# A change to a kernel

A Trainium2 kernel in Tile for eight cores. Each change is traced through the code before it is run; then its result is given, and at the end why.

## The inputs

From the reference program:

~~~python
kernel_name = 'mk_decoder_preln_d1_seqx_r4_095a4c'
~~~

The reference program's inputs, by name, type and shape, before any split over the cores:

~~~text
x: bfloat16 [4, 1024, 256]
ctx_1024: bfloat16 [4, 77, 256]
L0_attn_qkv_w: bfloat16 [768, 256]
L0_attn_qkv_b: bfloat16 [768]
L0_attn_out_w: bfloat16 [256, 256]
L0_attn_out_b: bfloat16 [256]
L0_xattn_Wq: bfloat16 [256, 256]
L0_xattn_bq: bfloat16 [256]
L0_xattn_Wk: bfloat16 [256, 256]
L0_xattn_bk: bfloat16 [256]
L0_xattn_Wv: bfloat16 [256, 256]
L0_xattn_bv: bfloat16 [256]
L0_xattn_Wo: bfloat16 [256, 256]
L0_xattn_bo: bfloat16 [256]
L0_ffn_W_router: bfloat16 [256, 8]
L0_ffn_b_router: bfloat16 [8]
L0_ffn_W1: bfloat16 [8, 256, 1024]
L0_ffn_b1: bfloat16 [8, 1024]
L0_ffn_W2: bfloat16 [8, 1024, 256]
L0_ffn_b2: bfloat16 [8, 256]
~~~

## The kernel

This version passes the check below. Parts that the changes do not touch are left out, as marked.

~~~python
import ml_dtypes
import numpy as np
import concourse.bass as bass
from concourse import mybir
from concourse.kernels.custom_comms.mesh import tile_mesh_allgather_device
from contextlib import ExitStack
BF = mybir.dt.bfloat16
F32 = mybir.dt.float32
AF = mybir.ActivationFunctionType
OP = mybir.AluOpType
AX = mybir.AxisListType
D, H, DH = 256, 16, 16
S, SQ, CTX = 1024, 512, 77
NE, FF = 8, 1024
I32 = mybir.dt.int32
ET = mybir.EngineType
PSUM = bass.MemoryType.PSUM
CHUNKS = ((0, 256), (256, 256))
def input_shard_spec():
    return {
        "x": (("core_a", "core_b"), None, None),
        "ctx_1024": (("core_a", "core_b"), None, None),
    }
# ... lines 24 to 48 left out
    dist = np.abs(il[:, None] - il[None, :]).astype(np.float32)
# ... lines 50 to 53 left out
def kernel(tc, ins, outs):
    nc = tc.nc
    ins = {k: v[:] for k, v in ins.items()}
# ... lines 57 to 65 left out
    def nosync(a, b):
        tc.add_manual_dep(a.ins, b.ins.name, mybir.DependencyInfo(mybir.DependencyClass.NoSync, mybir.DependencyReason.DATA), reason="order")
    def sync(a, b):
        tc.add_manual_dep(a.ins, b.ins.name, mybir.DependencyInfo(mybir.DependencyClass.Sync, mybir.DependencyReason.DATA), reason="order")
    with ExitStack() as es:
        cst = es.enter_context(tc.tile_pool(name="cst", bufs=1))
        wk = es.enter_context(tc.tile_pool(name="wk", bufs=2))
        pp = es.enter_context(tc.tile_pool(name="pp", bufs=6))
        pa = es.enter_context(ExitStack())
        ps2 = pa.enter_context(tc.tile_pool(name="ps2", bufs=3, space=PSUM))
        ps1 = pa.enter_context(tc.tile_pool(name="ps1", bufs=1, space=PSUM))
        late = {}
        class Te:
            chain = False
            last = None
            def _do(self, f, a, k):
                i = f(*a, **k)
                if self.chain and self.last is not None:
                    nosync(i, self.last)
                self.last = i if self.chain else None
                self.tail = i
                return i
            def matmul(self, *a, **k):
                return self._do(nc.tensor.matmul, a, k)
            def transpose(self, *a, **k):
                return self._do(nc.tensor.transpose, a, k)
        te = Te()
        class Dv:
            chain = False
            last = None
            def __getattr__(self, name):
                f = getattr(nc.vector, name)
                def g(*a, **k):
                    i = f(*a, **k)
                    if self.chain and self.last is not None:
                        nosync(i, self.last)
                    self.last = i if self.chain else None
                    return i
                return g
        dv = Dv()
        def C(shape, dt, name, tag=None):
            return cst.tile(shape, dt, name=name, tag=tag or name)
        def big(shape, dt, name):
            return ps2.tile(shape, dt, name=name, tag="sp")
        def pt(shape, dt, name):
            return ps1.tile(shape, dt, name=name, tag="ps1")
        def ac(shape, dt, name):
            return ps1.tile(shape, dt, name=name, tag="acc")
        def bv(shape, dt, name):
            return late["v"].tile(shape, dt, name=name, tag="bv")
        def bs(shape, dt, name):
            return late["v"].tile(shape, dt, name=name, tag="bs")
        def bm(shape, dt, name):
            return late["m"].tile(shape, dt, name=name, tag="bm")
        def by(shape, dt, name):
            return late["m"].tile(shape, dt, name=name, tag="by")
        flip = [0]
        def mix(shape, dt, name):
            flip[0] ^= 1
            return (pt if flip[0] else ac)(shape, dt, name)
        def order(insts):
            for a, b in zip(insts, insts[1:]):
                nosync(b, a)
            return insts[-1]
        c_tri = nc.inline_tensor(bf(np.triu(np.ones((128, 128)), 1)), name="c_tri")
        c_io = nc.inline_tensor(bf(np.tile(np.arange(1, 129), (128, 1))), name="c_io")
# ... lines 132 to 153 left out
        disti = C([128, 128], I32, "disti")
        dist = C([128, 128], F32, "dist")
        last_pool = order([
            nc.gpsimd.iota(disti[:], [[1, 128]], base=0, channel_multiplier=-1),
# ... lines 158 to 161 left out
        di = dv.scalar_tensor_tensor(dist[:], disti[:], -1.0, disti[:], OP.mult, OP.max)
        wqT = C([128, 2, H, 32], BF, "wqT")
        wkT = C([128, 2, H, 32], BF, "wkT")
        wvT = C([128, 2, H, DH], BF, "wvT")
        vaug = C([128, 8, H, 32], BF, "vaug", "share_b")
        nc.gpsimd.memset(wqT[:, :, :, 16:32], 0.0)
        nc.gpsimd.memset(wkT[:, :, :, 16:32], 0.0)
        nc.gpsimd.memset(vaug[:, :, :, 16:32], 1.0)
        mhalf = C([128, 4], F32, "mhalf")
        dv.memset(mhalf[:], -0.5)
        def rsqrt(mv, n, tag):
            y = wk.tile([128, n], F32, name=tag + "y", tag="rs_y")
            dv.tensor_scalar(y[:], mv[:, :, 1], 1e-5, None, OP.add)
            nc.gpsimd.tensor_tensor(y[:], y[:], mhalf[:, 0:n], OP.pow)
            return y
        def layernorm_steps(src, n, name, ps, norm, evac, dstT, after=None, first=None, xn=None, gap=0):
            st = wk.tile([128, n, 6], F32, name=name + "_st", tag="ln_st")
            mv = wk.tile([128, n, 2], F32, name=name + "_mv", tag="ln_mv")
            for i in range(n):
                a = dv.bn_stats(st[:, i, :], src(i))
                if after is not None:
                    nosync(a, after)
            for i in range(n):
                dv.bn_aggr(mv[:, i, :], st[:, i, :])
            rs = rsqrt(mv, n, name)
            if "s" in norm:
                nb = wk.tile([128, n], F32, name=name + "_nb", tag="ln_nb")
                dv.scalar_tensor_tensor(nb[:], mv[:, :, 0], -1.0, rs[:], OP.mult, OP.mult)
            if xn is None:
                xn = wk.tile([128, n, D], BF, name=name + "_xn", tag="ln_xn")
            last = None
            for _ in range(gap):
                yield last
            for i in range(n):
                if norm[i] == "v":
                    last = dv.tensor_scalar(xn[:, i, :], src(i), mv[:, i, 0:1], rs[:, i : i + 1], OP.subtract, OP.mult)
                else:
                    nc.scalar.activation(xn[:, i, :], src(i), AF.Identity, bias=nb[:, i : i + 1], scale=rs[:, i : i + 1])
            for _ in range(gap):
                yield last
            for j, e in enumerate(evac):
                p = ps([128, 2, 256], BF, name + "_T")
                for k in range(2):
                    i = 2 * j + k
                    for c in range(2):
                        t = te.transpose(p[:, c, 128 * k : 128 * k + 128], xn[:, i, 128 * c : 128 * c + 128], ident[:])
                        if first is not None:
                            nosync(t, first)
                (dv.tensor_copy if e == "v" else nc.scalar.copy)(dstT[:, :, 256 * j : 256 * j + 256], p[:])
                yield last
        def layernorm(*a, **k):
            for last in layernorm_steps(*a, **k):
                pass
            return last
        warm = C([128, 512], BF, "warm")
        dv.memset(warm[:], 1.0)
        def warm_up(n, after=None):
            wps = ac([128, 512], F32, "wps")
            for _ in range(n):
                m = te.matmul(wps[:], warm[:, 0:128], warm[:], start=True, stop=True)
                if after is not None:
                    nosync(m, after)
        warm_up(6)
        ex = C([128, H, 128], BF, "ex")
        def ex_heads(t):
            for h in range(4 * t, 4 * t + 4):
                nc.scalar.activation(ex[:, h, :], dist[:], AF.Exp, scale=-(0.5**h))
        ex_heads(0)
        for c in range(2):
            p = big([128, 6 * 128], BF, "wT")
            for i in range(6):
                te.transpose(p[:, 128 * i : 128 * i + 128], wqkv[:, i, 128 * c : 128 * c + 128], ident[:])
            pv = p[:].rearrange("p (h w e) -> p h w e", h=H, w=3)
            nc.scalar.copy(wqT[:, c, :, 0:16], pv[:, :, 0, :])
            nc.scalar.copy(wkT[:, c, :, 0:16], pv[:, :, 1, :])
            nc.scalar.copy(wvT[:, c], pv[:, :, 2, :])
        qcol = C([128, 4], F32, "qcol")
        vcolb = C([128, 4], BF, "vcolb")
        p = pt([128, 32], BF, "rqT")
        rqt = te.transpose(p[:], rq[0:32, :], ident[0:32, 0:32])
        nc.scalar.copy(qcol[:], p[:, 0:4])
        nc.scalar.copy(vcolb[:], p[:, 4:8])
        qT = C([128, 4, SQ], BF, "qT", "share_c")
        kT = C([128, 4, 2, 512], BF, "kT", "share_a")
        xnT = C([128, 2, S], BF, "xnT", "share_d")
        def prep_q(t, lo=0, n=512, ps=None):
            p = (ps or pt)([128, n], F32, "qp")
            for c in range(2):
                te.matmul(p[:], wqT[:, c, 4 * t : 4 * t + 4, :].rearrange("p h e -> p (h e)"), xnT[:, c, lo : lo + n], start=c == 0, stop=c == 1)
            dv.scalar_tensor_tensor(qT[:, t, lo : lo + n], p[:], qcol[:, t : t + 1], qtab[:, lo : lo + n], OP.add, OP.add)
        def prep_k(t, hf, lo=0, n=512, ps=None):
            p = (ps or pt)([128, n], F32, "kp")
            for c in range(2):
                te.matmul(p[:], wkT[:, c, 4 * t : 4 * t + 4, :].rearrange("p h e -> p (h e)"), xnT[:, c, 512 * hf + lo : 512 * hf + lo + n], start=c == 0, stop=c == 1)
            dv.scalar_tensor_tensor(kT[:, t, hf, lo : lo + n], ktab[:, hf, lo : lo + n], slope[:, t : t + 1], p[:], OP.mult, OP.add)
        def prep_v(kb, ps=None, cp=None):
            p = (ps or pt)([128, 2, 256], F32, "vp")
            for i in range(2):
                for c in range(2):
                    te.matmul(p[:, i, :], xnT[:, c, 128 * (kb + i) : 128 * (kb + i) + 128], wvT[:, c].rearrange("p h e -> p (h e)"), start=c == 0, stop=c == 1)
            (cp or dv.tensor_copy)(vaug[:, kb : kb + 2, :, 0:16], p[:].rearrange("p i (h e) -> p i h e", h=H))
        rows = C([128, 128], BF, "rows")
# ... lines 264 to 271 left out
        wrt = C([128, 2, NE], BF, "wrt")
        b2t = C([NE, D], BF, "b2t")
        tri = C([128, 128], BF, "tri")
        iota1 = C([128, 128], BF, "iota1")
# ... lines 276 to 280 left out
        zero1 = C([1, 128], BF, "zero1")
# ... lines 282 to 328 left out
        bvc = lambda c: colsb[:, 68 + c : 69 + c]
        def late_weights(pt, cp):
            wop = C([128, 2, 4, 4, 32], BF, "wop")
            nc.gpsimd.memset(wop[:], 0.0)
# ... lines 333 to 397 left out
            for c in range(2):
                te.matmul(p[:], bvc(c), xWoT[:, c, :], start=c == 0, stop=c == 1)
            dv.tensor_tensor(c2[:], p[:], bo1[:], OP.add)
            yield
            p = pt([CTX, D], F32, "vop")
            for c in range(2):
                te.matmul(p[:], ctxT[:, c, :], nT[:, c, :], start=c == 0, stop=False)
            te.matmul(p[:], ones1[:, 0:CTX], c2[:], start=False, stop=True)
            cp(vo[:], p[:])
            yield
        warm_up(7, rqt)
        ln_a = layernorm(lambda i: xt[:, i, :], 4, "ln1a", mix, "vvvv", "vs", xnT[:, :, 0:512], after=di, first=rqt)
        prep_q(0, 0, 256, pt)
        prep_k(0, 0, 0, 256, ac)
        def ln_other():
            return layernorm_steps(lambda i: xt[:, 4 + i, :], 4, "ln1b", pt, "vvvv", "vv", xnT[:, :, 512:1024], after=ln_a)
        attT = C([128, 4, SQ], BF, "attT")
        N = 32
        batches = [(0, t, 2 * hf + b) for hf in range(2) for t in range(2) for b in range(2)]
        batches += [(ch, t, b) for ch in range(2) for t in range(4) for b in range(4) if ch or t > 1]
        live = {}
        accs = {}
        oraws = {}
        def scores(n):
            ch, t, b = batches[n]
            q0 = 256 * ch
            sps = [big([128, 2, 2, 256], F32, "sp") for _ in range(2)]
            for kk in range(2):
                kb = 2 * b + kk
                for j in range(4):
                    r = 32 * j
                    te.matmul(sps[j // 2][:, j % 2, kk, :], kT[r : r + 32, t, kb // 4, 128 * (kb % 4) : 128 * (kb % 4) + 128], qT[r : r + 32, t, q0 : q0 + 256], start=True, stop=True, skip_group_check=True)
            live[n] = sps
        def exps(n):
            ch, t, b = batches[n]
            out = []
            for pr, sp in enumerate(live[n]):
                pe = pp.tile([128, 2, 2, 256], BF, name="pe")
                a = nc.scalar.activation(pe[:], sp[:], AF.Exp, scale=0.25)
                out.append(pe)
            live[n] = out
            return a
        def diagonal(n):
            ch, t, b = batches[n]
            for pr, pe in enumerate(live[n]):
                for kk in range(2):
                    o = 128 * (2 * b + kk) - 256 * ch
                    if 0 <= o < 256:
                        h0 = 4 * t + 2 * pr
                        (nc.gpsimd, dv)[pr].tensor_tensor(pe[:, :, kk, o : o + 128], pe[:, :, kk, o : o + 128], ex[:, h0 : h0 + 2, :], OP.mult)
        def pv(n):
            ch, t, b = batches[n]
            pair = ch == 0 and t < 2
            if b == 0 and (ch, t) != (0, 1):
                accs[0] = ps1.tile([128, 2, 256], F32, name="acc", tag="acc")
                if pair:
                    te.matmul(accs[0][:].rearrange("p i q -> p (i q)"), zero1[:], warm[0:1, :], start=True, stop=False, skip_group_check=True)
            acc = accs[0]
            reg = t if pair else 0
            pes = live.pop(n)
            for kk in range(2):
                kb = 2 * b + kk
                for j in range(4):
                    te.matmul(acc[32 * j : 32 * j + 32, reg, :], vaug[:, kb, 4 * t + j, :], pes[j // 2][:, j % 2, kk, :], start=kb == 0 and not pair, stop=kb == 7, skip_group_check=True)
            if b == 3:
                oraw = wk.tile([128, 256], BF, name="oraw")
                dv.tensor_copy(oraw[:], acc[:, reg, :])
                oraws[4 * ch + t] = oraw
        def dummy(n):
            for _ in range(n):
                te.matmul(accs[0][:, 1, :], warm[:, 0:128], warm[:, 0:256], start=False, stop=False, skip_group_check=True)
        def norm_a(g):
            p = pt([128, 8], F32, "lp")
            for i in range(2):
                te.matmul(p[:, 4 * i : 4 * i + 4], oraws[g][:, 128 * i : 128 * i + 128], selb[:], start=True, stop=True)
            rl = wk.tile([128, 8], F32, name="rl")
            dv.tensor_scalar(rl[:], p[:], 1e-30, 0.0, OP.subtract, OP.max)
            dv.reciprocal(rl[:], rl[:])
            rlb = wk.tile([128, 2, 4, 32], BF, name="rlb")
            dv.tensor_copy(rlb[:], rl[:].rearrange("p (n j) -> p n j", n=2).unsqueeze(3).to_broadcast([128, 2, 4, 32]))
            oraws[g] = (oraws[g], rlb)
        def norm_b(g):
            oraw, rlb = oraws.pop(g)
            p = pt([128, 256], F32, "rb")
            for i in range(2):
                te.matmul(p[:, 128 * i : 128 * i + 128], rlb[:, i].rearrange("p j e -> p (j e)"), ident[:], start=True, stop=True)
            ch, t = divmod(g, 4)
            dv.tensor_tensor(attT[:, t, 256 * ch : 256 * ch + 256], oraw[:], p[:], OP.mult)
        def attention(first, main, dum):
            te.chain = True
            scores(0)
            for n in range(N + 2):
                dv.chain = n >= 8
                if n < N:
                    a = exps(n)
                    if n == 0:
                        late_loads(a)
                if n >= 10 and n % 4 == 2:
                    norm_a(n // 4 - 1)
                if n >= 11 and n % 4 == 3 and n != 19:
                    norm_b(n // 4 - 1)
                if n == 8:
                    norm_a(0)
                if n == 9:
                    norm_b(0)
                for f in first.get(n, ()):
                    f()
                if n >= 2:
                    pv(n - 2)
                for f in main.get(n, ()):
                    f()
                if n + 1 < N:
                    dummy(dum(n))
                    scores(n + 1)
                if n < N:
                    diagonal(n)
            te.chain = dv.chain = False
            te.end = te.tail
            norm_a(7)
            norm_b(7)
        res = C([128, 4, D], F32, "res")
        class Chunk:
            pass
        def middle(k, ps, norm, gap):
            q = Chunk()
            chunks[k] = q
            t0 = 2 * k
            p = ps([128, 2, D], F32, "op")
            for i in range(2):
                tsl = slice(256 * k + 128 * i, 256 * k + 128 * i + 128)
                for t in range(4):
                    te.matmul(p[:, i, :], attT[:, t, tsl], woT[:, t].rearrange("p c o -> p (c o)"), start=t == 0, stop=False)
                te.matmul(p[:, i, :], ones1[:], outr[:], start=False, stop=True)
                dv.tensor_tensor(res[:, t0 + i, :], p[:, i, :], xt[:, t0 + i, :], OP.add)
                if gap and i == 0:
                    yield
            xn2T = C([128, 2, 256], BF, "xn2T%d" % k)
            yield from layernorm_steps(lambda i: res[:, t0 + i, :], 2, "ln2", ps, norm, "v", xn2T[:], gap=gap)
            p = ps([128, 2, CTX], F32, "xs")
            for i in range(2):
                tsl = slice(128 * i, 128 * i + 128)
                for c in range(2):
                    te.matmul(p[:, i, :], xn2T[:, c, tsl], gT[:, c, :], start=c == 0, stop=False)
                te.matmul(p[:, i, :], ones1[:, 0:128], kbr[:], start=False, stop=True)
            nm = wk.tile([128, 2], F32, name="nm")
            dv.tensor_reduce(nm[:], p[:], AX.X, OP.max)
            dv.tensor_scalar(nm[:], nm[:], -1.0 / 16, None, OP.mult)
            px = wk.tile([128, 2, CTX], BF, name="px")
            ls = wk.tile([128, 2], F32, name="ls")
            for i in range(2):
                nc.scalar.activation(px[:, i, :], p[:, i, :], AF.Exp, bias=nm[:, i : i + 1], scale=1.0 / 16, accum_out=ls[:, i : i + 1])
            for _ in range(gap):
                yield
            dv.reciprocal(ls[:], ls[:])
            for i in range(2):
                dv.tensor_scalar(px[:, i, :], px[:, i, :], ls[:, i : i + 1], None, OP.mult)
            for _ in range(gap):
                yield
            p = ps([CTX, 2, 128], BF, "pxT")
            for i in range(2):
                te.transpose(p[:, i, :], px[:, i, :], ident[:])
            pxT = wk.tile([CTX, 2, 128], BF, name="pxTs")
            dv.tensor_copy(pxT[:], p[:])
            yield
            p = ps([128, 2, D], F32, "xo")
            for i in range(2):
                for c in range(2):
                    te.matmul(p[:, i, :], xn2T[:, c, 128 * i : 128 * i + 128], xWoT[:, c, :], start=c == 0, stop=False)
                te.matmul(p[:, i, :], pxT[:, i, :], vo[:], start=False, stop=True)
                dv.tensor_tensor(res[:, t0 + i, :], p[:, i, :], res[:, t0 + i, :], OP.add)
                if gap and i == 0:
                    yield
            xn3 = C([128, 2, D], BF, "xn3%d" % k)
            xn3T = C([128, 2, 256], BF, "xn3T%d" % k)
            yield from layernorm_steps(lambda i: res[:, t0 + i, :], 2, "ln3", ps, norm, "v", xn3T[:], xn=xn3, gap=gap)
            q.xn3 = xn3
            p = ps([128, 2, NE], F32, "lg")
            for i in range(2):
                for c in range(2):
                    te.matmul(p[:, i, :], xn3T[:, c, 128 * i : 128 * i + 128], wrt[:, c, :], start=c == 0, stop=c == 1)
            lg = wk.tile([128, 2, NE], F32, name="lgs")
            dv.tensor_tensor(lg[:], p[:], brb[:].unsqueeze(1).to_broadcast([128, 2, NE]), OP.add)
            m8 = wk.tile([128, 2, 8], F32, name="m8")
            sel = wk.tile([128, 2, NE], BF, name="sel")
            for i in range(2):
                dv.max(m8[:, i, :], lg[:, i, :])
            dv.tensor_tensor(sel[:], lg[:], m8[:, :, 1:2].to_broadcast([128, 2, NE]), OP.is_ge)
            for _ in range(gap):
                yield
            p = ps([128, 2, 2, NE], F32, "pos")
            te.matmul(p[:, 0].rearrange("p i e -> p (i e)"), tri[:], sel[:].rearrange("p i e -> p (i e)"), start=True, stop=True)
            te.matmul(p[0:1, 1].rearrange("p i e -> p (i e)"), onesc[:], sel[:].rearrange("p i e -> p (i e)"), start=True, stop=True)
            s1 = C([128, 2, NE], F32, "s1%d" % k)
            dv.scalar_tensor_tensor(s1[:], p[:, 0], 1.0, sel[:], OP.add, OP.mult)
            cf = wk.tile([1, 2, NE], F32, name="cf")
            q.cnt = C([1, NE], I32, "cnt%d" % k)
            dv.tensor_copy(cf[:], p[0:1, 1])
            dv.tensor_tensor(cf[:, 0], cf[:, 0], cf[:, 1], OP.max)
            dv.tensor_scalar(q.cnt[:], cf[:, 0], 1.0, 128.0, OP.max, OP.min)
            q.d = C([128, 2, NE, 128], BF, "d%d" % k, ("d0", "share_d")[k])
            nm = wk.tile([128, 2], F32, name="nm2")
            ee = wk.tile([128, 2, NE], F32, name="ee")
            s2 = wk.tile([128, 2], F32, name="s2")
            wm = wk.tile([128, 2, NE], F32, name="wm")
            wmb = wk.tile([128, 2, NE], BF, name="wmb")
            dv.tensor_scalar(nm[:], m8[:, :, 0], -1.0, None, OP.mult)
            for i in range(2):
                nc.scalar.activation(ee[:, i, :], lg[:, i, :], AF.Exp, bias=nm[:, i : i + 1])
            for _ in range(gap):
                yield
            for h in range(4):
                for e in range(2 * h, 2 * h + 2):
                    for i in range(2):
                        dv.tensor_scalar(q.d[:, i, e, :], iota1[:], s1[:, i, e : e + 1], None, OP.is_equal)
                yield
            for i in range(2):
                dv.scalar_tensor_tensor(wm[:, i, :], lg[:, i, :], m8[:, i, 1:2], ee[:, i, :], OP.is_ge, OP.mult, accum_out=s2[:, i : i + 1])
            dv.reciprocal(s2[:], s2[:])
            for i in range(2):
                dv.tensor_scalar(wm[:, i, :], wm[:, i, :], s2[:, i : i + 1], None, OP.mult)
            dv.tensor_copy(wmb[:], wm[:])
# ... lines 619 to 621 left out
            for i in range(2):
                te.transpose(p[:, i, :], wmb[:, i, :], ident[:])
            q.wmT = C([NE, 2, 128], BF, "wmT%d" % k)
            dv.tensor_copy(q.wmT[:], p[:])
            yield
            p = ps([128, NE, 2], F32, "wsl")
            for e in range(NE):
                for i in range(2):
                    te.matmul(p[:, e, i : i + 1], q.d[:, i, e, :], wmb[:, i, e : e + 1], start=True, stop=True, skip_group_check=True)
            q.ws = C([128, NE, 2], F32, "ws%d" % k)
            dv.tensor_copy(q.ws[:], p[:])
            yield
            q.p = C([128, NE, 2, 128], BF, "p%d" % k, ("p0", "share_c")[k])
            for h in range(4):
                p = ps([128, 2, 2, 128], BF, "pT")
                for e in range(2):
                    for i in range(2):
                        te.transpose(p[:, e, i, :], q.d[:, i, 2 * h + e, :], ident[:])
                (nc.scalar.copy if norm != "vv" and h % 2 else dv.tensor_copy)(q.p[:, 2 * h : 2 * h + 2], p[:])
                yield
        def shapes(q, k):
            ld, ns = nc.values_load_multi_w_load_instructions(q.cnt[:], engines=[ET.PE, ET.DVE, ET.Activation], min_val=1, max_val=128, skip_runtime_bounds_check_because="clamped to 1..128 when computed")
            if k == 0:
                for i in ld:
                    nosync(i, te.end)
            q.reg = {}
            for eng, pat in ((nc.tensor, [(128, 1)]), (nc.vector, [(128, 4)]), (nc.scalar, [(128, 4)])):
                one, two, four, wide = (eng.to_reg(v) for v in (1, 2, 4, 128))
                pat = [(wide, four)]
                for e in range(0, NE, 2):
                    rs, sh = [], []
                    for d in range(2):
                        a = eng.shape_register(16 * k + 2 * (e + d))
                        b = eng.shape_register(16 * k + 2 * (e + d) + 1)
                        rs += [a, b]
                        sh += [[(one, ns[e + d]), (wide, two)], [(one, ns[e + d])] + ([] if eng is nc.tensor else pat)]
                        q.reg[eng, e + d] = [a, b]
                    m = eng.move_shape(rs, sh)
                    for d in range(2):
                        q.reg[eng, e + d].append(m)
        def mmx(q, e, which, out, lhsT, rhs, start, stop):
            r = q.reg[nc.tensor, e]
            i = te.matmul(out.shape_from_register(r[which]), lhsT, rhs.shape_from_register(r[which]), start=start, stop=stop, skip_group_check=True)
            nosync(i, r[2])
        def evx(q, e, which, eng, out, src, bias=None):
            r = q.reg[eng, e]
            o, s = out.shape_from_register(r[which]), src.shape_from_register(r[which])
            if bias is None:
                i = eng.tensor_copy(o, s) if eng is nc.vector else eng.activation(o, s, AF.Copy)
            elif eng is nc.vector:
                i = eng.tensor_scalar(o, s, bias, 0.0, OP.add, OP.max)
            else:
                i = eng.activation(o, s, AF.Relu, bias=bias)
            nosync(i, r[2])
        def experts(k):
            q = chunks[k]
            shapes(q, k)
            xgs = {}
            xn3 = q.xn3
            yacc = by([128, 2, D], F32, "ya")
            te.matmul(yacc[:].rearrange("p i d -> p (i d)"), zero1[:], warm[0:1, :], start=True, stop=False, skip_group_check=True)
            for i in range(2):
                te.matmul(yacc[:, i, :], q.wmT[:, i, :], b2t[:], start=False, stop=False, skip_group_check=True)
            hTs, yps = {}, {}
            def gath(e):
                p = (bv, bs)[e % 2]([128, 2, 2, 128], F32, "gp")
                for c in range(2):
                    for i in range(2):
                        mmx(q, e, 1, p[:, c, i, :], xn3[:, i, 128 * c : 128 * c + 128], q.d[:, i, e, :], True, True)
                xgs[e] = wk.tile([128, 2, 2, 128], BF, name="xg", bufs=4)
                evx(q, e, 1, (nc.vector, nc.scalar)[e % 2], xgs[e][:].rearrange("p c i s -> p (c i) s"), p[:].rearrange("p c i s -> p (c i) s"))
            def up(e, h):
                if h == 0:
                    hTs[e] = [wk.tile([128, 4, 2, 128], BF, name="hT" + n, bufs=2) for n in "vs"]
                for w, ps in enumerate((bv, bs)):
                    p = ps([128, 2, 2, 128], F32, "hp")
                    for f in range(2):
                        for c in range(2):
                            fo = 128 * (4 * h + 2 * w + f)
                            mmx(q, e, 0, p[:, f], w1[:, e, c, fo : fo + 128], xgs[e][:, c], c == 0, c == 1)
                    for f in range(2):
                        evx(q, e, 0, (nc.vector, nc.scalar)[w], hTs[e][w][:, 2 * h + f], p[:, f], b1c(e, 4 * h + 2 * w + f))
            def down(e):
                p = bv([128, 2, 2, 128], F32, "yp")
                hT = hTs.pop(e)
                for d in range(2):
                    for f in range(8):
                        mmx(q, e, 0, p[:, d], w2[:, e, f, 128 * d : 128 * d + 128], hT[f // 2 % 2][:, 2 * (f // 4) + f % 2], f == 0, f == 7)
                evx(q, e, 1, nc.vector, yTs[e % 2][:].rearrange("p d i s -> p (d i) s"), p[:].rearrange("p d i s -> p (d i) s"))
            def turn(e):
                yps[e] = []
                for i in range(2):
                    p = (bv, bs)[i]([128, D], BF, "yt")
                    for d in range(2):
                        te.transpose(p[:, 128 * d : 128 * d + 128], yTs[e % 2][:, d, i, :], ident[:])
                    y = wk.tile([128, D], BF, name="ys%d" % i, bufs=3)
                    yps[e].append(y)
                    if i == 0:
                        dv.tensor_scalar(y[:], p[:], q.ws[:, e, 0:1], None, OP.mult)
                    else:
                        nc.scalar.activation(y[:], p[:], AF.Copy, scale=q.ws[:, e, 1:2])
            def back(e):
                y = yps.pop(e)
                for i in range(2):
                    te.matmul(yacc[:, i, :], q.p[:, e, i, :], y[i][:], start=False, stop=e == NE - 1, skip_group_check=True)
            gath(0)
            gath(1)
            yield
            for s in range(NE + 3):
# ... lines 731 to 737 left out
                if 1 <= s <= NE:
                    down(s - 1)
                    yield
                if 2 <= s <= NE + 1:
                    turn(s - 2)
                    yield
                if 3 <= s:
                    back(s - 3)
            q.mine = C([128, 2, D], BF, "mine%d" % k)
            dv.tensor_tensor(q.mine[:], yacc[:], res[:, 2 * k : 2 * k + 2, :], OP.add)
        def gather(k):
            q = chunks[k]
            every = C([128, 8, 2 * D], BF, "every%d" % k, ("share_a", "share_b")[k])
            tile_mesh_allgather_device(tc, every[:], q.mine[:].rearrange("p i d -> p (i d)"), "R p f -> S p R f", replica_groups=[list(range(8))])
            o = out.rearrange("(r t p) d -> p r t d", r=8, p=128)
            for r in range(8):
                eng = (nc.sync, nc.scalar)[r % 2 * k]
                eng.dma_start(o[:, r, 2 * k : 2 * k + 2, :], every[:, r, :].rearrange("p (t d) -> p t d", t=2))
        chunks = {}
        def pull(g, n):
            for _ in range(n):
                if next(g, "end") == "end":
                    return False
            return True
        lw = late_weights(pt, dv.tensor_copy)
        ga = middle(0, pt, "vv", 1)
        lno = ln_other()
        first, main = {}, {}
        def at(n, where, f, *a):
            where.setdefault(n, []).append(lambda: f(*a))
        at(0, first, prep_k, 0, 0, 256, 256, pt)
        at(0, main, prep_q, 1, 0, 256, ac)
        at(1, first, prep_k, 1, 0)
        at(1, main, prep_v, 0, ac)
        at(1, main, pull, lno, 1)
        at(1, main, ex_heads, 1)
        at(2, first, prep_v, 2)
        at(2, main, pull, lno, 1)
        at(3, main, prep_k, 0, 1)
        at(4, first, prep_v, 4)
# ... lines 778 to 787 left out
        for n, t in ((13, 0), (17, 1), (20, 2), (25, 3)):
            at(n, first if n in (13, 17) else main, prep_q, t, 256, 256)
        for n, where in ((11, main), (12, first), (12, main), (13, main), (14, first), (14, main), (15, first), (15, main), (16, first), (16, main), (17, main), (18, main)):
            at(n, where, pull, lw, 1)
        at(19, first, norm_b, 3)
        for n, where in ((19, main), (20, first), (21, first), (21, main), (22, main), (23, main), (24, first), (24, main), (25, first), (26, first), (26, main), (27, main), (28, first), (28, main), (29, first), (29, main), (30, first), (30, main), (31, main)):
            at(n, where, pull, ga, 1)
        attention(first, main, lambda n: 0 if n < 10 else 1 if n in (19, 20, 24, 25) else 4)
        pull(ga, 999)
        pa.close()
        late["v"] = es.enter_context(tc.tile_pool(name="psv", bufs=3, space=PSUM, reuse_waits="tile"))
        late["m"] = es.enter_context(tc.tile_pool(name="psm", bufs=1, space=PSUM, reuse_waits="tile"))
        gb = middle(1, bm, "vs", 0)
        pull(gb, 999)
        pull(experts(0), 999)
        gather(0)
        pull(experts(1), 999)
        gather(1)
~~~

## The check

Each version is built for the chip and then run in the instruction-level simulator with its race detector on. The run must end, and the outputs must be finite and agree with the reference within bounds. A version can fail by a data race, a semaphore race, a deadlock, NaN or inf, wrong values, a read of memory that it has not written, or a refusal by the build. The simulator fills memory that was never written with NaN and refuses most reads of bytes that still belong to an earlier tile. Tile gives a tile its slot at its first write; tiles of one tag take their slots in the order in which the code first writes them, while other ready work may be reordered; a deadlock over slots is found when the kernel is built.

## Change 1, to the kernel above

~~~diff
--- before.py
+++ after.py
@@ -90,11 +90,13 @@
             def transpose(self, *a, **k):
                 return self._do(nc.tensor.transpose, a, k)
         te = Te()
-        class Dv:
+        class Ordered:
             chain = False
             last = None
+            def __init__(self, eng):
+                self.eng = eng
             def __getattr__(self, name):
-                f = getattr(nc.vector, name)
+                f = getattr(self.eng, name)
                 def g(*a, **k):
                     i = f(*a, **k)
                     if self.chain and self.last is not None:
@@ -102,7 +104,7 @@
                     self.last = i if self.chain else None
                     return i
                 return g
-        dv = Dv()
+        dv, sc = Ordered(nc.vector), Ordered(nc.scalar)
         def C(shape, dt, name, tag=None):
             return cst.tile(shape, dt, name=name, tag=tag or name)
         def big(shape, dt, name):
@@ -119,6 +121,8 @@
             return late["m"].tile(shape, dt, name=name, tag="bm")
         def by(shape, dt, name):
             return late["m"].tile(shape, dt, name=name, tag="by")
+        def cur(shape, dt, name):
+            return (by if late else pt)(shape, dt, name)
         flip = [0]
         def mix(shape, dt, name):
             flip[0] ^= 1
@@ -196,7 +200,7 @@
                 if norm[i] == "v":
                     last = dv.tensor_scalar(xn[:, i, :], src(i), mv[:, i, 0:1], rs[:, i : i + 1], OP.subtract, OP.mult)
                 else:
-                    nc.scalar.activation(xn[:, i, :], src(i), AF.Identity, bias=nb[:, i : i + 1], scale=rs[:, i : i + 1])
+                    sc.activation(xn[:, i, :], src(i), AF.Identity, bias=nb[:, i : i + 1], scale=rs[:, i : i + 1])
             for _ in range(gap):
                 yield last
             for j, e in enumerate(evac):
@@ -207,7 +211,7 @@
                         t = te.transpose(p[:, c, 128 * k : 128 * k + 128], xn[:, i, 128 * c : 128 * c + 128], ident[:])
                         if first is not None:
                             nosync(t, first)
-                (dv.tensor_copy if e == "v" else nc.scalar.copy)(dstT[:, :, 256 * j : 256 * j + 256], p[:])
+                (dv.tensor_copy if e == "v" else sc.copy)(dstT[:, :, 256 * j : 256 * j + 256], p[:])
                 yield last
         def layernorm(*a, **k):
             for last in layernorm_steps(*a, **k):
@@ -225,22 +229,22 @@
         ex = C([128, H, 128], BF, "ex")
         def ex_heads(t):
             for h in range(4 * t, 4 * t + 4):
-                nc.scalar.activation(ex[:, h, :], dist[:], AF.Exp, scale=-(0.5**h))
+                sc.activation(ex[:, h, :], dist[:], AF.Exp, scale=-(0.5**h))
         ex_heads(0)
         for c in range(2):
             p = big([128, 6 * 128], BF, "wT")
             for i in range(6):
                 te.transpose(p[:, 128 * i : 128 * i + 128], wqkv[:, i, 128 * c : 128 * c + 128], ident[:])
             pv = p[:].rearrange("p (h w e) -> p h w e", h=H, w=3)
-            nc.scalar.copy(wqT[:, c, :, 0:16], pv[:, :, 0, :])
-            nc.scalar.copy(wkT[:, c, :, 0:16], pv[:, :, 1, :])
-            nc.scalar.copy(wvT[:, c], pv[:, :, 2, :])
+            sc.copy(wqT[:, c, :, 0:16], pv[:, :, 0, :])
+            sc.copy(wkT[:, c, :, 0:16], pv[:, :, 1, :])
+            sc.copy(wvT[:, c], pv[:, :, 2, :])
         qcol = C([128, 4], F32, "qcol")
         vcolb = C([128, 4], BF, "vcolb")
         p = pt([128, 32], BF, "rqT")
         rqt = te.transpose(p[:], rq[0:32, :], ident[0:32, 0:32])
-        nc.scalar.copy(qcol[:], p[:, 0:4])
-        nc.scalar.copy(vcolb[:], p[:, 4:8])
+        sc.copy(qcol[:], p[:, 0:4])
+        sc.copy(vcolb[:], p[:, 4:8])
         qT = C([128, 4, SQ], BF, "qT", "share_c")
         kT = C([128, 4, 2, 512], BF, "kT", "share_a")
         xnT = C([128, 2, S], BF, "xnT", "share_d")
@@ -433,7 +437,7 @@
             out = []
             for pr, sp in enumerate(live[n]):
                 pe = pp.tile([128, 2, 2, 256], BF, name="pe")
-                a = nc.scalar.activation(pe[:], sp[:], AF.Exp, scale=0.25)
+                a = sc.activation(pe[:], sp[:], AF.Exp, scale=0.25)
                 out.append(pe)
             live[n] = out
             return a
@@ -478,7 +482,7 @@
             oraws[g] = (oraws[g], rlb)
         def norm_b(g):
             oraw, rlb = oraws.pop(g)
-            p = pt([128, 256], F32, "rb")
+            p = cur([128, 256], F32, "rb")
             for i in range(2):
                 te.matmul(p[:, 128 * i : 128 * i + 128], rlb[:, i].rearrange("p j e -> p (j e)"), ident[:], start=True, stop=True)
             ch, t = divmod(g, 4)
@@ -511,13 +515,11 @@
                     scores(n + 1)
                 if n < N:
                     diagonal(n)
-            te.chain = dv.chain = False
+            norm_a(7)
             te.end = te.tail
-            norm_a(7)
-            norm_b(7)
         res = C([128, 4, D], F32, "res")
         class Chunk:
-            pass
+            ready = False
         def middle(k, ps, norm, gap):
             q = Chunk()
             chunks[k] = q
@@ -545,7 +547,7 @@
             px = wk.tile([128, 2, CTX], BF, name="px")
             ls = wk.tile([128, 2], F32, name="ls")
             for i in range(2):
-                nc.scalar.activation(px[:, i, :], p[:, i, :], AF.Exp, bias=nm[:, i : i + 1], scale=1.0 / 16, accum_out=ls[:, i : i + 1])
+                sc.activation(px[:, i, :], p[:, i, :], AF.Exp, bias=nm[:, i : i + 1], scale=1.0 / 16, accum_out=ls[:, i : i + 1])
             for _ in range(gap):
                 yield
             dv.reciprocal(ls[:], ls[:])
@@ -602,13 +604,15 @@
             wmb = wk.tile([128, 2, NE], BF, name="wmb")
             dv.tensor_scalar(nm[:], m8[:, :, 0], -1.0, None, OP.mult)
             for i in range(2):
-                nc.scalar.activation(ee[:, i, :], lg[:, i, :], AF.Exp, bias=nm[:, i : i + 1])
+                sc.activation(ee[:, i, :], lg[:, i, :], AF.Exp, bias=nm[:, i : i + 1])
             for _ in range(gap):
                 yield
             for h in range(4):
                 for e in range(2 * h, 2 * h + 2):
                     for i in range(2):
                         dv.tensor_scalar(q.d[:, i, e, :], iota1[:], s1[:, i, e : e + 1], None, OP.is_equal)
+                if h == 3:
+                    q.ready = True
                 yield
             for i in range(2):
                 dv.scalar_tensor_tensor(wm[:, i, :], lg[:, i, :], m8[:, i, 1:2], ee[:, i, :], OP.is_ge, OP.mult, accum_out=s2[:, i : i + 1])
@@ -637,7 +641,7 @@
                 for e in range(2):
                     for i in range(2):
                         te.transpose(p[:, e, i, :], q.d[:, i, 2 * h + e, :], ident[:])
-                (nc.scalar.copy if norm != "vv" and h % 2 else dv.tensor_copy)(q.p[:, 2 * h : 2 * h + 2], p[:])
+                (sc.copy if late and h % 2 else dv.tensor_copy)(q.p[:, 2 * h : 2 * h + 2], p[:])
                 yield
         def shapes(q, k):
             ld, ns = nc.values_load_multi_w_load_instructions(q.cnt[:], engines=[ET.PE, ET.DVE, ET.Activation], min_val=1, max_val=128, skip_runtime_bounds_check_because="clamped to 1..128 when computed")
@@ -665,23 +669,27 @@
             nosync(i, r[2])
         def evx(q, e, which, eng, out, src, bias=None):
             r = q.reg[eng, e]
+            eo = dv if eng is nc.vector else sc
             o, s = out.shape_from_register(r[which]), src.shape_from_register(r[which])
             if bias is None:
-                i = eng.tensor_copy(o, s) if eng is nc.vector else eng.activation(o, s, AF.Copy)
+                i = eo.tensor_copy(o, s) if eng is nc.vector else eo.activation(o, s, AF.Copy)
             elif eng is nc.vector:
-                i = eng.tensor_scalar(o, s, bias, 0.0, OP.add, OP.max)
+                i = eo.tensor_scalar(o, s, bias, 0.0, OP.add, OP.max)
             else:
-                i = eng.activation(o, s, AF.Relu, bias=bias)
+                i = eo.activation(o, s, AF.Relu, bias=bias)
             nosync(i, r[2])
         def experts(k):
             q = chunks[k]
             shapes(q, k)
             xgs = {}
             xn3 = q.xn3
-            yacc = by([128, 2, D], F32, "ya")
-            te.matmul(yacc[:].rearrange("p i d -> p (i d)"), zero1[:], warm[0:1, :], start=True, stop=False, skip_group_check=True)
-            for i in range(2):
-                te.matmul(yacc[:, i, :], q.wmT[:, i, :], b2t[:], start=False, stop=False, skip_group_check=True)
+            yacc = None
+            def begin():
+                yacc = by([128, 2, D], F32, "ya")
+                te.matmul(yacc[:].rearrange("p i d -> p (i d)"), zero1[:], warm[0:1, :], start=True, stop=False, skip_group_check=True)
+                for i in range(2):
+                    te.matmul(yacc[:, i, :], q.wmT[:, i, :], b2t[:], start=False, stop=False, skip_group_check=True)
+                return yacc
             hTs, yps = {}, {}
             def gath(e):
                 p = (bv, bs)[e % 2]([128, 2, 2, 128], F32, "gp")
@@ -719,7 +727,7 @@
                     if i == 0:
                         dv.tensor_scalar(y[:], p[:], q.ws[:, e, 0:1], None, OP.mult)
                     else:
-                        nc.scalar.activation(y[:], p[:], AF.Copy, scale=q.ws[:, e, 1:2])
+                        sc.activation(y[:], p[:], AF.Copy, scale=q.ws[:, e, 1:2])
             def back(e):
                 y = yps.pop(e)
                 for i in range(2):
@@ -741,6 +749,8 @@
                 if 2 <= s <= NE + 1:
                     turn(s - 2)
                     yield
+                if s == 3:
+                    yacc = begin()
                 if 3 <= s:
                     back(s - 3)
             q.mine = C([128, 2, D], BF, "mine%d" % k)
@@ -754,13 +764,15 @@
                 eng = (nc.sync, nc.scalar)[r % 2 * k]
                 eng.dma_start(o[:, r, 2 * k : 2 * k + 2, :], every[:, r, :].rearrange("p (t d) -> p t d", t=2))
         chunks = {}
+        pulled = {}
         def pull(g, n):
             for _ in range(n):
+                pulled[g] = pulled.get(g, 0) + 1
                 if next(g, "end") == "end":
                     return False
             return True
         lw = late_weights(pt, dv.tensor_copy)
-        ga = middle(0, pt, "vv", 1)
+        ga = middle(0, cur, "vv", 1)
         lno = ln_other()
         first, main = {}, {}
         def at(n, where, f, *a):
@@ -793,13 +805,37 @@
         for n, where in ((19, main), (20, first), (21, first), (21, main), (22, main), (23, main), (24, first), (24, main), (25, first), (26, first), (26, main), (27, main), (28, first), (28, main), (29, first), (29, main), (30, first), (30, main), (31, main)):
             at(n, where, pull, ga, 1)
         attention(first, main, lambda n: 0 if n < 10 else 1 if n in (19, 20, 24, 25) else 4)
-        pull(ga, 999)
         pa.close()
         late["v"] = es.enter_context(tc.tile_pool(name="psv", bufs=3, space=PSUM, reuse_waits="tile"))
         late["m"] = es.enter_context(tc.tile_pool(name="psm", bufs=1, space=PSUM, reuse_waits="tile"))
-        gb = middle(1, bm, "vs", 0)
-        pull(gb, 999)
-        pull(experts(0), 999)
+        sc.chain = True
+        e0 = experts(0)
+        pull(e0, 1)
+        norm_b(7)
+        pull(e0, 1)
+        pull(ga, 1)
+        pull(e0, 1)
+        gb = middle(1, bm, "vv", 1)
+        going = True
+        while going:
+            going = pull(gb, 1)
+            pull(e0, 1)
+            if chunks[1].ready:
+                break
+            pull(ga, 1)
+        while pulled[e0] < 30:
+            pull(e0, 1)
+            pull(gb, 1)
+        e1 = experts(1)
+        pull(e1, 1)
+        more = [True, True]
+        while more[0]:
+            more = [pull(e0, 1), pull(gb, 1)]
+            pull(e1, 1)
+        te.chain = dv.chain = sc.chain = False
         gather(0)
-        pull(experts(1), 999)
+        te.chain = dv.chain = sc.chain = True
+        while pull(e1, 1):
+            pass
+        te.chain = dv.chain = sc.chain = False
         gather(1)
~~~

### Trace

1. Hunks in order.
 - `Dv` becomes `Ordered(eng)`, giving `dv` and a new `sc` on the Scalar queue.
 - `cur` picks `by` once `late` is filled, else `pt`.
 - Many `nc.scalar.*` calls become `sc.*`, with the same operands.
 - `norm_b` and `middle(0)` now take PSUM through `cur`.
 - `attention` ends with `norm_a(7)` and leaves the chains on. `te.end` is now the last matmul of `norm_a(7)`.
 - `Chunk.ready` is set after the fourth block of `q.d`.
 - The copy of `pT` to `q.p` is on Scalar for odd `h` when `late`.
 - `evx` goes through `dv`/`sc`.
 - `yacc` is created by `begin()` at `s == 3`.
 - `pulled` counts the pulls.
 - The tail interleaves `ga`, `gb`, `e0` and `e1`, with `gather(0)` inside.

2. Wrapper. `self.eng` is set in `__init__`, and `__getattr__` fires only for missing names, so `chain`, `last` and `eng` do not recurse. `g` returns the instruction, so `late_loads(a)` and `nosync(i, r[2])` still get one. `sc.chain` is False until after `pa.close()`, so earlier Scalar work is unordered as before.

3. Hidden pieces. Lines 619 to 621 and 731 to 737 are left out. They may hold yields, so the counts below carry that margin.

4. Yields of `middle` with gap 1: `op` 1; ln2 2, 3, 4; exp 5; px scale 6; pxT 7; `xo` 8; ln3 9, 10, 11; `sel` 12; `ee` 13; `q.d` 14 to 17; perhaps a hidden one; `wmT`; `wsl`; four `pT`. The total is 23 or 24. The attention table has 19 pulls of `ga`, so `ga` stops either after the `wmT` copy (hidden yield) or after `wsl` (none). Does it hold a `pt` tile across `pa.close()`? In both positions the last `p` has already been copied by `dv.tensor_copy`, and the next `ps(...)` call evaluates `cur` anew. No tile of the closed pool is used later.

5. First pull of `e0`. It runs `shapes(q, 0)`, `gath(0)` and `gath(1)`. They need `q.cnt`, `q.xn3` and all of `q.d`, which are written by yield 17, and 19 pulls have been made. The loads get `nosync(i, te.end)`. That matmul depends on `oraws[7]`, written by pv(31), and on nothing from the experts, so no cycle arises.

6. `norm_b(7)`. `oraws[7]` became a pair in `norm_a(7)` before it. It writes `attT[:, 3, 256:512]`. `gb` reads `attT` from its first pull, which comes later in the text. `cur` gives `by`, shape [128, 256] F32, 1024 bytes, one bank.

7. PSUM. The old pools were three two-bank `sp` tiles plus `ps1` and `acc`, 8 banks. The new ones are `bv` 3, `bs` 3, `bm` 1, `by` 1, also 8. `by` now serves `norm_b(7)`, the rest of `ga`, and both `yacc`. Can `ga` ask for `by` while `yacc` holds it? That would be a slot deadlock, since the yacc release is the late `q.mine` read and the chains keep text order.

8. `e0` by hand, taking two yields for the hidden `up` part. Pull 1: gath. s=0: 2, 3. s=1: 4, 5, down(0) 6. s=2: 7, 8, down(1) 9, turn(0) 10. s=3: 11, 12, 13, turn(1) 14. Pull 15 starts with `begin()` and back(0). More hidden yields would only move `begin` later. Even one per trip gives pulls 2; 3, 4; 5 to 7; 8 to 10, with `begin` in pull 11.
 Before the loop `e0` has 3 pulls and `ga` 20. Iteration i gives `e0` 3+i, and `ga` 20+i after it. `ga` allocates its last `pT` at pull 24 at the latest, iteration 4, when `e0` stands at 7. So `by` is free of `ga` before `begin` in either count.

9. Values needed by `e0`. turn(0) reads `q.ws`; `ga` reaches it by pull 20, before the loop. back(0) reads `q.p`, complete at iteration 4. `begin` reads `q.wmT`, done by pull 19. In Python, `back` closes over the `yacc` of `experts`, rebound by `yacc = begin()` before `back(s - 3)` at s=3. The inner `yacc` is a local that is returned. Fine.

10. `gb`. It uses only `bm`. The yield after `i == 0` holds `bm` for `op` and `xo`, but nobody else asks for it. The second group starts with start=True in the same bank; that clears bits, not data, as the Trainium skill's PSUM page states, and group 0 is already complete. Collision of PE i=1 with the Vector read of i=0 in one bank: the tracker serializes a same-bank pair of two engines.
 `ready` comes at pull 17, iteration 17, `e0` at 20. Then ten trips bring `e0` to 30 and `gb` to 27, beyond its 25. So chunk 1's `ws`, `p` and `wmT` exist before `e1` begins.

11. Shared SBUF. `d1` takes `share_d` from `xnT`, whose last reads are in the attention preps. `p1` takes `share_c` from `qT`, last read by scores(31). `wk` tags have two slots: when `gb` starts, only `wmb` of `ga` is live, and `gb` writes its own `wmb` after pull 17, when `ga` has ended. No slot wait points forward in the text.

12. `e0` beside `e1`. Both use `yTs[e % 2]`. Could down(0) of `e1` overwrite `yTs[0]` before turn(6) of `e0` reads it? s=7 takes e0 pulls 27 to 30, ending at turn(5). Pull 31 is back(4), down(7); 32 turn(6); 33 back(5), turn(7); 34 back(6), back(7), `mine`. `e1` has pull 1 before the loop and reaches pull 5 at its end. Its down(0) is pull 6, after turn(7). The values are kept under this count. With another hidden count this margin could differ; 30 being exactly the end of s=7 fits two yields.

13. Slots in that overlap. `hT` has 2 buffers; up(0,0) of `e1` comes after down(7) of `e0`. `xg` has 4; all ups of `e0` are past at pull 30. `ys` has 3; `e1` does not turn before `e0` ends. `by`: the second `begin` is after `q.mine` of chunk 0, so the slot is released earlier in the text.

14. Shape registers. `shape_register(16 * k + ...)` gives 0 to 15 for chunk 0 and 16 to 31 for chunk 1, so overlap does not clobber. The loads for k=1 have no edge to `te.end`, but read `cnt1`, whose write is tracked, and every user has `nosync(i, r[2])`. Integer registers of k=0 are consumed by `move_shape` at its start.

15. Chains. `te`, `dv` and `sc` follow text order, every data edge points backward in the text, and slot waits do too; the Pool `pow` steps are unchained but depend only on earlier steps. No cycle. Toggling the chains around `gather(0)` keeps `last`, as no wrapped call occurs between. `gather(0)` reads `mine0`, written by the last pull of `e0`. `every0` takes `share_a` from `kT`, dead since scores(31).

16. Operand legality. `sc.copy` reads PSUM BF and writes SBUF. `norm="vv"` for `gb` drops `nb`, which no "v" branch reads. The other SBUF tags are unchanged.

17. Weighing. No fault was followed to an end. The riskiest access is `yacc` in `by` beside the rest of `ga`, closed by `if s == 3: yacc = begin()` against the pull counts. Next is `yTs` shared by `e0` and `e1`, closed by `while pulled[e0] < 30`. The residue is the hidden yields. The forecast is that the version passes.

Verdict before the run: it passes the check (chance of passing: 85 in 100).

### Result

The version passed the check.

## Why change 1 passed

A near version deadlocked:

~~~text
concourse.bass_interp.DeadlockException: Deadlock detected!
Tile pT_1761 (needed by I-1762, InstMatmult from kernel.py::82) is waiting for a slot of tag 'bm' of pool 'psm' (bufs=1); all of that tag's slots are held by op_1737.
If the tiles on a line above must be live at the same time, raise bufs= for their tag or give some of them another tag.
Core 0, ins I-1763, InstMatmult from kernel.py::82 deadlocked waiting for instruction I-1762, InstMatmult from kernel.py::82 to start in instruction I-1763
Core 0, ins I-1764, InstMatmult from kernel.py::82 deadlocked waiting for instruction I-1763, InstMatmult from kernel.py::82 to start in instruction I-1764
[cut]
~~~

From that version to this one:

~~~diff
--- before.py
+++ after.py
@@ -123,5 +123,5 @@
             return late["m"].tile(shape, dt, name=name, tag="by")
         def cur(shape, dt, name):
-            return (bm if late else pt)(shape, dt, name)
+            return (by if late else pt)(shape, dt, name)
         flip = [0]
         def mix(shape, dt, name):
@@ -765,6 +765,8 @@
                 eng.dma_start(o[:, r, 2 * k : 2 * k + 2, :], every[:, r, :].rearrange("p (t d) -> p t d", t=2))
         chunks = {}
+        pulled = {}
         def pull(g, n):
             for _ in range(n):
+                pulled[g] = pulled.get(g, 0) + 1
                 if next(g, "end") == "end":
                     return False
@@ -814,5 +816,5 @@
         pull(ga, 1)
         pull(e0, 1)
-        gb = middle(1, cur, "vv", 1)
+        gb = middle(1, bm, "vv", 1)
         going = True
         while going:
@@ -822,4 +824,7 @@
                 break
             pull(ga, 1)
+        while pulled[e0] < 30:
+            pull(e0, 1)
+            pull(gb, 1)
         e1 = experts(1)
         pull(e1, 1)
~~~

The easiest place to break is a one-slot PSUM tag shared by two generators that alternate. With `gap` 1, `middle` yields at `if gap and i == 0` while its `op` tile is half done. The second half of `op` comes only at the next pull. Tag 'bm' has `bufs=1`, so with `te.chain` on no other generator may ask for it in between.

The near version returned `bm` from `cur` and built `gb` with `cur`. In the first loop trip `pull(gb, 1)` takes `op`, then `pull(ga, 1)` asks 'bm' for a `pT`. The message names this pair: `pT_1761` waits, `op_1737` holds the slot. With `te.chain` on, gb's later matmuls on `op` follow the `pT` transposes, so the slot cannot free first. Both the rule and the pair come from the code and the message.

Here `cur` returns `by`, and `gb = middle(1, bm, "vv", 1)` alone uses 'bm'. On 'by', `norm_b(7)` is finished before ga's 20th pull, and the remaining user, `yacc`, is first written by `begin()` at `s == 3`. By the two-yield count that is e0's pull 15, while ga's last `pT` falls by loop trip 4, with e0 at 7.

The added `while pulled[e0] < 30` keeps `e1` behind `e0` on `yTs`. The near version's message says nothing about that loop (not run separately).

On a chip. No chip run of this version is shown, and a pass in the simulator leaves that open.

The trace in hindsight. The forecast was right. Step 10 decided it ("It uses only `bm`"), with steps 7 and 8 keeping `yacc` away from ga on 'by'. Two side remarks are false.

Step 11: "only `wmb` of `ga` is live". Its last readers are the `wsl` matmuls, traced in ga's pull 19 or 20, both before `gb` is built. No reader of it remains, and the conclusion stands.

Step 5: "all of `q.d`" overstates what the first pull of `e0` needs. `gath(e)` reads `q.d[:, i, e, :]`, so `gath(0)` and `gath(1)` need only the blocks of experts 0 and 1. All blocks are written by then, so nothing changes.

Steps 4, 8, 12 and 13 rest on left-out lines. The two-yield `up` count in 8 and 12 is a guess. The pass settles the slot order; it does not show the yield count itself. Recounts agree: 19 table pulls, 23 or 24 yields, `ready` in trip 17 with e0 at 20, and, on the two-yield count, e1 at 5 pulls when e0 ends at 34.

To carry over. When generators that yield with a PSUM tile half written are interleaved under a chained engine order, check for each one-slot tag that no other generator asks for it between two pulls of the holder, and count pulls where two users share a tag in turn.
